# A change to a kernel

A Trainium2 kernel in raw Bass. Each change is traced through the code before it is run; then its result is given, and at the end why.

## The inputs

From the reference program:

~~~python
kernel_name = 'mk_decoder_preln_d1_seqx_r8_1f55f2'
~~~

The reference program's inputs, by name, type and shape:

~~~text
x: float32 [4, 256, 256]
ctx_512: float32 [4, 1601, 64]
L0_attn_wq: float32 [2048, 256]
L0_attn_wk: float32 [512, 256]
L0_attn_wv: float32 [512, 256]
L0_attn_wo: float32 [256, 2048]
L0_xattn_Wq: float32 [256, 256]
L0_xattn_Wkv_expand: float32 [512, 64]
L0_xattn_Wout: float32 [256, 256]
L0_ffn_w_gate: float32 [256, 1024]
L0_ffn_w_up: float32 [256, 1024]
L0_ffn_w_down: float32 [1024, 256]
~~~

## The kernel

This version passes the check below. Parts that the changes do not touch are left out, as marked.

~~~python
from contextlib import ExitStack
import numpy as np
import concourse.bass as bass
from concourse import mybir
ALU = mybir.AluOpType
ACT = mybir.ActivationFunctionType
AX = mybir.AxisListType
F32 = mybir.dt.float32
F32R = mybir.dt.float32r
BF16 = mybir.dt.bfloat16
P = 128
B, S, D = 4, 256, 256
KT = D // P
TT = S // P
H, KV, HD = 32, 8, 64
R = H // KV
HALF = HD // 2
WIN = 32
QB = 32
NQB = S // QB
WK = QB + WIN
PAIRS = KV // 2
GROUPS = KV // 4
QG = GROUPS * R
RG = QG + GROUPS
XH, XD, L = 16, 16, 64
HG = XH * XD // P
HPT = P // XD
# ... lines 29 to 35 stand in the diff
EPS = 1e-5
MASKED = -1.0e37
LAG_T, LAG_V = 3, 4
# ... lines 39 to 56 stand in the diff
    if name in FFN_USES:
        n = FFN_ORDER.index((name, b))
        return NM + n % NF, n // NF
    return PLACE[name, b]
def cross_heads(j):
    if j < XU0:
        return [HPT * (j // 2) + j % 2 + 2 * k for k in range(4)]
    j -= XU0
    return [HPT * (j // 4) + 4 * (j // 2 % 2) + j % 2 + 2 * k for k in range(2)]
def build(nc, x, ctxT, wqk, wv, wo, xwq, xwk, xwv, xwo, wgu, wd, trig, masks, ident, rowmask, out):
    es = ExitStack()
    with es:
        def sb(name, shape, dt=F32):
            return es.enter_context(nc.sbuf_tensor(name, shape, dt))
        def sem(name):
            return es.enter_context(nc.semaphore(name))
        wqk_sb = sb("wqk_sb", [P, KT, RG, 2, P])
        wv_sb = sb("wv_sb", [P, KT, KV * HD])
        wo_sb = sb("wo_sb", [P, PAIRS, R, D])
        xwq_sb = sb("xwq_sb", [P, KT, D])
        xwk_sb = sb("xwk_sb", [L, D])
        xwv_sb = sb("xwv_sb", [L, D])
        xwo_sb = sb("xwo_sb", [P, HG, D])
        wgu_hi = sb("wgu_hi", [P, KT, 2, FC * 4, P], F32R)
        wgu_lo = sb("wgu_lo", [P, KT, 2, FC * 4, P], F32R)
# ... lines 82 to 93 stand in the diff
        moments = sb("moments", [P, 3, TT, 2])
        vareps = sb("vareps", [P, 3, TT])
        power = sb("power", [P, 1])
        rstd = sb("rstd", [P, 3, TT])
        xn = sb("xn", [P, TT, D])
        xnT = sb("xnT", [P, 2, KT, S])
        x3_hi = sb("x3_hi", [P, KT, S], F32R)
        x3_lo = sb("x3_lo", [P, KT, S], F32R)
        q2p = [t[:].rearrange("p k s -> p (k s)").rearrange("p (t g n) -> p t g n", t=TT, g=HG)
               for t in (x3_hi, x3_lo)]
        rope = sb("rope", [P, 2, 2, 2, S])
        qs = sb("qs", [P, PAIRS, NQB, R, QB])
        first_out = sb("first_out", [P, PAIRS, R, P])
        second_out = qs[:, :, 0:NQB // TT].rearrange("p c u r s -> p c (u r s)").rearrange("p c (r n) -> p c r n", r=R)
# ... lines 108 to 115 stand in the diff
        pT = sb("pT", [P, 2, 512])
        ctx_sb = sb("ctx_sb", [L, S])
        k2p = [sb("k2_hi", [P, HG, S], F32R), sb("k2_lo", [P, HG, S], F32R)]
        v2z = sb("v2z", [P, TT, XH, 2 * XD])
# ... lines 120 to 127 stand in the diff
        part = sb("part", [P, 4, S], BF16)
        wins = sb("wins", [P, 4, S], BF16)
        ps = es.enter_context(nc.psum_tensor("ps", [P, 8, 512], F32))
        s_ident = sem("s_ident")
        s_trig = sem("s_trig")
        s_masks = sem("s_masks")
# ... lines 134 to 136 left out
        s_wrest = [sem(f"s_w{n}") for n in ("wo", "xattn", "d")]
# ... lines 138 to 142 left out
        s_zero = sem("s_zero")
        s_cbf = sem("s_cbf")
        s_filled = [sem(f"s_filled{k}") for k in range(NM + NF)]
        s_drained = [sem(f"s_drained{k}") for k in range(NM + NF)]
        s_stats = sem("s_stats")
        s_mom = sem("s_mom")
        s_power = sem("s_power")
        s_var = sem("s_var")
        s_rstd = sem("s_rstd")
        s_xn = sem("s_xn")
        s_sums = sem("s_sums")
# ... lines 154 to 160 stand in the diff
        s_max = sem("s_max")
        s_sub = sem("s_sub")
        s_exp = sem("s_exp")
        s_sum = sem("s_sum")
        s_inv = sem("s_inv")
# ... lines 166 to 169 left out
        s_oT = sem("s_oT")
        s_k2hi = sem("s_k2hi")
        s_kx = sem("s_kx")
        s_k4 = sem("s_k4")
# ... lines 174 to 179 left out
        s_part = sem("s_part")
        s_wins = sem("s_wins")
        s_kept = sem("s_kept")
        s_out = sem("s_out")
        kx = nc.dram_tensor("kx", (2, P, HG * S), F32, kind="Internal").ap()
# ... lines 185 to 191 stand in the diff
            return bank(name, b).rearrange("p (t n) -> p t n", t=4)
        def wait_filled(eng, name, b):
            k, n = ring_use(name, b)
            eng.wait_ge(s_filled[k], n + 1)
        def wait_drained(eng, name, b):
            k, n = ring_use(name, b)
            eng.wait_ge(s_drained[k], n + 1)
        def before(b):
            return b - 1 if b else None
# ... lines 201 to 203 left out
            return s_drained[ring_use(name, b)[0]]
        def free_ring(eng, n):
            if (n - 3) % RG < GROUPS:
                eng.wait_ge(s_kd, GROUPS * ((n - 3) // RG) + (n - 3) % RG + 1)
# ... lines 208 to 214 stand in the diff
        @block.sync
        def _(sp):
            def v_blocks(b):
                for t in range(TT):
                    wait_drained(sp, f"v{t}", b)
                for j in range(P // QB):
                    for own in range(2):
                        at = (j + own) // (P // QB)
# ... lines 223 to 246 stand in the diff
            def load_x(b):
                return x[b].rearrange("(t p) d -> p t d", p=P)
            sp.dma_start(x_ln[:], load_x(0)).then_inc(s_xln, 16)
            sp.dma_start(ident_sb[:], ident).then_inc(s_ident, 16)
            for g in (QG, QG + 1):
                sp.dma_start(wqk_sb[:, :, g], wqk[:, :, g]).then_inc(s_wk, 16)
            sp.dma_start(trig_sb[:], trig).then_inc(s_trig, 16)
            sp.dma_start(rowmask_sb[:], rowmask).then_inc(s_masks, 16)
# ... lines 255 to 272 stand in the diff
            wait_filled(sp, "xv", None)
            sp.dma_start(ctx_sb[:], ctxT[1]).then_inc(s_ctx, 16)
            cross_keys(1)
            for b in range(B):
# ... lines 277 to 286 stand in the diff
                    v_blocks(b)
                if b + 2 < B:
                    wait_filled(sp, "xv", b)
                    sp.dma_start(ctx_sb[:], ctxT[b + 2]).then_inc(s_ctx, 16)
                if b + 1 < B:
                    cross_keys(b + 2)
                wait_drained(sp, "down", b)
                sp.dma_start(out[b].rearrange("(t p) d -> p t d", p=P), x_res[:]).then_inc(s_out, 16)
                if b + 1 < B:
                    sp.wait_ge(s_out, 16 * (b + 1))
                    sp.dma_start(x_res[:], load_x(b + 1)).then_inc(s_xres, 16)
            sp.wait_ge(s_out, 16 * B)
        @block.tensor
        def _(pe):
# ... lines 301 to 304 left out
            def transpose_norm(name, b, n):
                claim(name, b)
                o = half_banks(name, b)
                for t in range(TT):
                    mm = transpose_tile(o[:, :, t * P:(t + 1) * P], t, n)
                mm.then_inc(filled(name, b), 1)
            def transpose_tile(o, t, n):
                pe.wait_ge(s_xn, TT * (n - 1) + t + 1)
                for k in range(KT):
                    mm = pe.transpose(o[:, k, :], xn[:, t, k * P:(k + 1) * P], ident_sb[:])
                return mm
            def rope_group(name, b, g, halves=(0, 1)):
                if 0 in halves:
                    claim(name, b)
                o = half_banks(name, b)
                for half in halves:
                    for k in range(KT):
                        mm = pe.matmul(o[:, half, :], wqk_sb[:, k, g, half, :], xnT[:, 0, k, :],
                                       start=(k == 0), stop=(k == KT - 1))
                if 1 in halves:
                    mm.then_inc(filled(name, b), 1)
            def v_tile(name, b, t):
                claim(name, b)
                for k in range(KT):
                    mm = pe.matmul(bank(name, b), xnT[:, 0, k, t * P:(t + 1) * P], wv_sb[:, k, :],
                                   start=(k == 0), stop=(k == KT - 1))
                mm.then_inc(filled(name, b), 1)
            def unit_scores(b, i):
# ... lines 333 to 340 left out
                o = ps[:, BANK_S + i % 2, :]
                if i < NQB:
# ... lines 343 to 345 left out
                    at = 0 if i == 0 else WK
                    pe.matmul(o, ident_bf[:], mask_sb[:, at:at + WK].unsqueeze(1).broadcast_to([P, KV, WK]),
                              start=True, stop=False, skip_group_check=True)
                    for p in range(PAIRS):
                        mm = pe.matmul(o[:, p * P:(p + 1) * P], qs[:, p, i].rearrange("p r s -> p (r s)"),
                                       kd[:, p, :, i * QB:i * QB + WK], start=False, stop=(p == PAIRS - 1),
                                       skip_group_check=True)
# ... lines 353 to 373 stand in the diff
                for use in FFN_USES[-NF:]:
                    wait_drained(pe, use, b - 1)
            def unit_transpose(b, i):
                u = UNITS * b + i
# ... lines 378 to 382 left out
                for c in range(4):
                    mm = pe.transpose(ps[:, BANK_PT + i % 2, c * P:(c + 1) * P],
                                      prob[:, i % ND, c * P:(c + 1) * P], ident_sb[:])
                mm.then_inc(s_tr, 1)
            def unit_values(b, i):
                u = UNITS * b + i
                pe.wait_ge(s_pT, u + 1)
                pT_i = pT[:, i % 2, :].rearrange("p (c n) -> p c n", c=4)
# ... lines 391 to 403 stand in the diff
                        wait_drained(pe, "xv", before(b))
                        pe.wait_ge(s_oT, NQB * (b + 1))
                    if j == XU0:
                        pe.wait_ge(s_o2T, TT * b + 1)
                    tile = 0 if j < XU0 else 1
                    heads = cross_heads(j)
                    g = heads[0] // HPT
                    for kt in range(tile + 1):
                        for k, h in enumerate(heads):
                            quad = h % HPT // 2
                            o = ps[32 * quad:32 * quad + 32, BANK_O, :].rearrange("p (g s) -> p g s", g=HG)
                            mm = pe.matmul(o[:, g, tile * P:(tile + 1) * P], v2z[:, kt, h, :],
                                           pT_i[:, k * (tile + 1) + kt, :], start=(h % 2 == 0 and kt == 0),
                                           stop=(h % 2 == 1 and kt == tile), skip_group_check=True)
                mm.then_inc(s_av, 1)
            def window_out(b, t, pair):
                use = f"wo{t}"
                if pair == 0:
                    claim(use, b)
                    pe.wait_ge(s_oT, NQB * b + NQB // TT * (t + 1))
                    if b == 0 and t == 0:
                        pe.wait_ge(s_wo, 16)
                for r in range(R):
                    mm = pe.matmul(half_banks(use, b)[:, 0, :], window_o[t][:, pair, r, :],
                                   wo_sb[:, pair, r, :], start=(pair == 0 and r == 0),
                                   stop=(pair == PAIRS - 1 and r == R - 1))
                if pair == PAIRS - 1:
                    mm.then_inc(filled(use, b), 1)
            def latent_kv(b, n):
                pe.wait_ge(s_ctx, 16 * n)
                claim("xk", b)
                for g in range(HG):
                    mm = pe.matmul(half_banks("xk", b)[:, g, :], xwk_sb[:, g * P:(g + 1) * P], ctx_sb[:],
                                   start=True, stop=True)
                mm.then_inc(filled("xk", b), 1)
                claim("xv", b)
                for t in range(TT):
                    mm = pe.matmul(half_banks("xv", b)[:, t, :], ctx_sb[:, t * P:(t + 1) * P], xwv_sb[:],
                                   start=True, stop=True)
# ... lines 443 to 448 stand in the diff
                wait_drained(pe, f"ln2{t}", b)
                if b == 0 and t == 0:
                    pe.wait_ge(s_xw, 16 * 2)
                for g in range(HG):
                    for k in range(KT):
                        mm = pe.matmul(quarter_banks(f"xq{t}", b)[:, g, :], xwq_sb[:, k, g * P:(g + 1) * P],
                                       xnT[:, 1, k, t * P:(t + 1) * P], start=(k == 0), stop=(k == KT - 1))
                mm.then_inc(filled(f"xq{t}", b), 1)
            def cross_out(b, t):
                pe.wait_ge(s_o2T, TT * b + t + 1)
                claim(f"out{t}", b)
                for g in range(HG):
                    mm = pe.matmul(half_banks(f"out{t}", b)[:, 0, :], o2T[:, g, t * P:(t + 1) * P],
                                   xwo_sb[:, g, :], start=(g == 0), stop=(g == HG - 1))
                mm.then_inc(filled(f"out{t}", b), 1)
            def gate_up(b, c, j):
                for w, name in enumerate(("gate", "up")):
# ... lines 466 to 469 left out
                    for n, (wp, xp, k, m) in enumerate(by_hi + by_lo):
                        if xp is x3_lo and use == "gate00":
                            wait_drained(pe, "ln3", b)
                        mm = pe.matmul(half_banks(use, b)[:, m, :], wp[:, k, w, c * 4 + 2 * j + m, :],
                                       xp[:, k, :], start=(n == 0), stop=(xp is x3_lo and k == KT - 1),
                                       skip_group_check=True)
                    mm.then_inc(filled(use, b), 1)
            def down(b, c):
                if c == 0:
                    claim("down", b)
                    if b == 0:
                        pe.wait_ge(s_wd, 16)
                for j in range(4):
                    pe.wait_ge(s_kept, 4 * (FC * b + c) + j + 1)
                    for t in range(TT):
                        mm = pe.matmul(half_banks("down", b)[:, t, :], hidden[:, c, j, t * P:(t + 1) * P],
                                       wd_sb[:, c * 4 + j, :], start=(c == 0 and t == 0 and j == 0),
                                       stop=(c == FC - 1 and j == 3), skip_group_check=True)
                if c == FC - 1:
                    mm.then_inc(filled("down", b), 1)
            def batch(b, more):
                for i in range(HEAD, NQB + LAG_V):
# ... lines 492 to 495 left out
                    if i == NQB + LAG_V - 1 and more:
                        transpose_norm("ln1", b, 3 * b + 2)
                    if i >= NQB:
                        window_out(b, 0, pair=i - NQB)
                    if i >= LAG_V:
                        unit_values(b, i - LAG_V)
                n = 3 * b + (3 if more else 2)
                if more:
                    wait_drained(pe, "ln1", b)
                    v_tile("v0", b, 0)
                window_out(b, 1, pair=0)
                cross_norm(b, 0, n)
                window_out(b, 1, pair=1)
                cross_q(b, 0)
                for p in range(2, PAIRS):
                    window_out(b, 1, pair=p)
                if more:
                    v_tile("v1", b, 1)
                    rope_group("k0", b, QG)
                cross_norm(b, 1, n)
                if more:
                    rope_group("k1", b, QG + 1)
                cross_q(b, 1)
                for i in range(XU + LAG_V):
                    if i in X_FILL and more:
                        rope_group(f"q{X_FILL[i]}", b, X_FILL[i])
                    if i < XU:
                        unit_scores(b, NQB + i)
                    if LAG_T <= i < XU + LAG_T:
                        unit_transpose(b, NQB + i - LAG_T)
                    if i >= LAG_V:
                        unit_values(b, NQB + i - LAG_V)
                    if i == OUT0_AT:
# ... lines 529 to 534 stand in the diff
                    pe.wait_ge(s_wlo, WCHUNKS)
                pe.wait_ge(s_x3hi, b + 1)
                for c in range(FC):
                    for j in range(2):
                        gate_up(b, c, j)
                if more:
                    unit_scores(b + 1, 0)
                    latent_kv(b, b + 2)
                down(b, 0)
                if more:
                    unit_scores(b + 1, 1)
                    unit_scores(b + 1, 2)
                down(b, 1)
            pe.wait_ge(s_ident, 16)
            transpose_norm("ln1", None, 1)
            wait_drained(pe, "ln1", None)
            pe.wait_ge(s_wk, 16 * GROUPS)
            rope_group("k0", None, QG)
            rope_group("k1", None, QG + 1)
            pe.wait_ge(s_wv, 16)
            v_tile("v0", None, 0)
            v_tile("v1", None, 1)
            for g in range(QG):
                pe.wait_ge(s_wq[g // 2], 16)
                rope_group(f"q{g}", None, g)
            pe.wait_ge(s_xkv, 16 * 2)
            latent_kv(None, 1)
            pe.wait_ge(s_cbf, 2)
            pe.wait_ge(s_zero, 2)
            for i in range(HEAD):
                unit_scores(0, i)
            for b in range(B):
                batch(b, b + 1 < B)
        @block.vector
        def _(dve):
# ... lines 570 to 583 left out
            def normalise(src, which, n, t, prior=None):
# ... lines 585 to 587 left out
                dve.tensor_scalar(xn[:, t, :], src[:, t, :], moments[:, which, t, 0:1],
                                  rstd[:, which, t:t + 1], ALU.subtract, ALU.mult).then_inc(s_xn, 1)
            def rope_group(name, b, n):
                wait_filled(dve, name, b)
                if n > 2:
                    free_ring(dve, n)
                src = half_banks(name, b)
                t = rope[:, (n - 1) % 2]
                dve.tensor_tensor(t[:, 0], src, trig_sb[:, 0:1, :].broadcast_to([P, 2, S]), ALU.mult)
                for at in (0, 64):
                    here = slice(64 - at, P - at)
                    ins = dve.tensor_tensor(t[at:at + 64, 1], src[here],
                                            trig_sb[here, 1:2, :].broadcast_to([64, 2, S]), ALU.mult)
                ins.then_inc(drained(name, b), 1)
            def unit_shape(i):
                return dict(g=8 if i < NQB else (4 if i - NQB < XU0 else 2))
            def unit_max(b, i):
                u = UNITS * b + i
                g = unit_shape(i)["g"]
                src = ps[:, BANK_S + i % 2, :].rearrange("p (g k) -> p g k", g=g)
# ... lines 608 to 615 left out
                dve.tensor_tensor(prob[:, i % ND, :].rearrange("p (g k) -> p g k", g=g), src,
                                  mx[:, i % ND, 0:g].unsqueeze(2).broadcast_to([P, g, 512 // g]),
                                  ALU.subtract).then_inc(s_sub, 1)
            def unit_sum(b, i):
# ... lines 620 to 622 left out
                if i < NQB:
                    dve.tensor_reduce(total[:, i % ND, 0:g],
                                      prob[:, i % ND, :].rearrange("p (g k) -> p g k", g=g),
# ... lines 626 to 636 left out
            def sparsify(b, c):
# ... lines 638 to 650 left out
                dve.tensor_tensor(wins[:, 1, :], part[:, 1, :], b01, ALU.subtract)
                dve.tensor_tensor(wins[:, 2, :], b23, part[:, 2, :], ALU.subtract)
                dve.tensor_tensor(wins[:, 3, :], part[:, 3, :], b23, ALU.add).then_inc(s_wins, 1)
                dve.wait_ge(s_wins, n)
                for j, (op, least) in enumerate(((ALU.is_ge, 2.0), (ALU.is_ge, 1.0), (ALU.is_ge, 0.0),
# ... lines 656 to 658 left out
            def add_out(b):
                wait_filled(dve, "down", b)
                dve.tensor_tensor(x_res[:], half_banks("down", b), x_res[:], ALU.add)\
                   .then_inc(drained("down", b), 1)
            def queries_rest(b, t):
                dve.wait_ge(s_q2hi, TT * b + t + 1)
                dve.scalar_tensor_tensor(q2p[1][:, t], quarter_banks(f"xq{t}", b)[:, 0:HG, :], XD ** -0.5,
                                         q2p[0][:, t].bitcast(F32), ALU.mult, ALU.subtract)\
                   .then_inc(drained(f"xq{t}", b), 1)
            def keys_rest(b):
# ... lines 669 to 672 left out
                dve.tensor_tensor(k2p[1][:], half_banks("xk", b), k2p[0][:].bitcast(F32), ALU.subtract)\
                   .then_inc(drained("xk", b), 1)
            def next_group(name, b, k):
                rope_group(name, b, RG * (b + 1) + k)
            def batch(b, more):
                for i in range(HEAD, NQB + LAG_V):
# ... lines 679 to 682 left out
                if more:
# ... lines 684 to 686 left out
                    for t in range(TT):
                        normalise(x_ln, 0, 3 * b + 2, t, ("ln3", b - 1) if b else ("ln1", None))
                dve.wait_ge(s_xres, 16 * (b + 1))
                n = 3 * b + (3 if more else 2)
                for t in range(TT):
                    row_moments(x_res, 1, n, t, "wo", b)
                    normalise(x_res, 1, n, t, ("ln1", b) if more else ("ln3", b - 1))
                    if t == 0:
                        queries_rest(b, 0)
                if more:
                    next_group("k0", b, 1)
                    next_group("k1", b, 2)
                queries_rest(b, 1)
                for i in range(XU + LAG_V):
# ... lines 701 to 704 left out
                    if i in X_FILL and more:
                        next_group(f"q{X_FILL[i]}", b, 3 + X_FILL[i])
                    if i == OUT0_AT + 1:
                        row_moments(x_res, 2, n + 1, 0, "out", b)
                    if i == OUT0_AT + 2:
# ... lines 710 to 715 stand in the diff
                if more:
                    next_group("q7", b, 10)
                for j in range(2):
                    chunk_values(b, 0, j)
# ... lines 720 to 722 left out
                if more:
                    unit_max(b + 1, 0)
                sparsify(b, 1)
                if more:
                    keys_rest(b)
                    for i in range(1, HEAD):
# ... lines 729 to 732 left out
            dve.memset(kd[:, :, :, 0:WIN], 0.0).then_inc(s_zero, 1)
# ... lines 734 to 739 left out
            dve.tensor_copy(ident_bf[:], ident_sb[:]).then_inc(s_cbf, 1)
            dve.wait_ge(s_trig, 16)
            for g in range(GROUPS):
                rope_group(f"k{g}", None, g + 1)
            for g in range(QG):
# ... lines 745 to 751 stand in the diff
                unit_max(0, i)
                unit_sum(0, i - 1)
            for b in range(B):
                batch(b, b + 1 < B)
        @block.gpsimd
        def _(pool):
# ... lines 758 to 762 left out
            def rope_sums(name, b, n):
# ... lines 764 to 766 left out
                if name[0] == "q":
                    to = qs[:, 2 * (g // R):2 * (g // R) + 2, :, g % R, :]
                    cos, sin = (t[:, k].rearrange("p c (u s) -> p c u s", s=QB) for k in (0, 1))
                else:
                    to = cos = t[:, 0]
                    sin = t[:, 1]
                pool.tensor_tensor(to, cos, sin, ALU.add).then_inc(s_sums, 1)
            def unit_norm(b, i):
                u = UNITS * b + i
                g = 8 if i < NQB else (4 if i - NQB < XU0 else 2)
                pool.wait_ge(s_inv, u + 1)
                p = prob[:, i % ND, :].rearrange("p (g k) -> p g k", g=g)
                pool.tensor_tensor(p, p, inv[:, i % ND, 0:g].unsqueeze(2).broadcast_to([P, g, 512 // g]),
# ... lines 780 to 794 stand in the diff
                inverse_root(1, n, (0,))
                inverse_root(1, n, (1,))
                if more:
                    next_group(b, "k0", 1)
                    next_group(b, "k1", 2)
                for i in range(XU + LAG_V):
                    if 1 <= i <= XU:
                        unit_norm(b, NQB + i - 1)
                    if i in X_FILL and more:
# ... lines 804 to 823 stand in the diff
        def _(act):
            def copy_norm(name, b, which):
                wait_filled(act, name, b)
                act.activation(xnT[:, which], half_banks(name, b), ACT.Copy)\
                   .then_inc(drained(name, b), 1)
            def v_copy(name, b, t):
                wait_filled(act, name, b)
                act.activation(v_sb[:, t, :], bank(name, b), ACT.Copy).then_inc(drained(name, b), 1)
            def keys(G, n):
                act.wait_ge(s_sums, n)
                for e in range(2):
                    ins = act.activation(kd[:, 2 * G:2 * G + 2, e, WIN:], rope[:, (n - 1) % 2, 0], ACT.Copy,
                                         scale=rowmask_sb[:, HPT + e:HPT + e + 1])
                ins.then_inc(s_kd, 1)
            def cross_norm(b, t):
                wait_filled(act, f"ln2{t}", b)
                act.activation(xnT[:, 1, :, t * P:(t + 1) * P], quarter_banks(f"ln2{t}", b)[:, 0:KT, :], ACT.Copy)\
                   .then_inc(drained(f"ln2{t}", b), 1)
            def cross_queries(b, t):
                wait_filled(act, f"xq{t}", b)
                act.activation(q2p[0][:, t], quarter_banks(f"xq{t}", b)[:, 0:HG, :], ACT.Copy,
                               scale=XD ** -0.5).then_inc(s_q2hi, 1)
            def unit_exp(b, i):
                u = UNITS * b + i
                if i < NQB:
                    act.wait_ge(s_sub, NQB * b + i + 1)
                    act.activation(prob[:, i % ND, :], prob[:, i % ND, :], ACT.Exp, scale=HD ** -0.5)\
# ... lines 851 to 856 left out
                for h in range(g):
                    ins = act.activation(prob[:, i % ND, h * k:(h + 1) * k],
                                         ps[:, BANK_S + i % 2, h * k:(h + 1) * k], ACT.Exp,
                                         bias=mx[:, i % ND, h:h + 1], accum_out=total[:, i % ND, h:h + 1])
                ins.then_inc(s_exp, 1)
            def unit_pT(b, i):
                u = UNITS * b + i
                act.wait_ge(s_tr, u + 1)
                if u >= 2:
                    act.wait_ge(s_av, u - 1)
                act.activation(pT[:, i % 2, :], ps[:, BANK_PT + i % 2, :], ACT.Copy).then_inc(s_pT, 1)
# ... lines 868 to 876 stand in the diff
                act.activation(o2T[:, :, tile], ps[:, BANK_O, :].rearrange("p (g s) -> p g s", g=HG)[:, :, tile],
                               ACT.Copy).then_inc(s_o2T, 1)
            def latent_kv(b):
                wait_filled(act, "xk", b)
                if b is not None:
                    act.wait_ge(s_kx, 32 * (b + 1))
                act.activation(k2p[0][:], half_banks("xk", b), ACT.Copy).then_inc(s_k2hi, 1)
                wait_filled(act, "xv", b)
                src = half_banks("xv", b).rearrange("p t (h e d) -> p t h e d", h=XH // 2, e=2)
                for e in range(2):
                    for t in range(TT):
# ... lines 888 to 895 stand in the diff
                act.activation(hidden[:, c, 2 * j:2 * j + 2, :], half_banks(use, b), ACT.Silu)\
                   .then_inc(drained(use, b), 1)
            def magnitudes(b, c, j):
                wait_drained(act, f"up{c}{j}", b)
# ... lines 900 to 903 left out
            def batch(b, more):
                for i in range(HEAD, NQB + LAG_V):
                    if i == NQB + LAG_V - 1 and more:
                        copy_norm("ln1", b, 0)
                    if LAG_T <= i < NQB + LAG_T:
                        unit_pT(b, i - LAG_T)
                    if i >= LAG_V:
# ... lines 911 to 918 stand in the diff
                    cross_norm(b, t)
                    cross_queries(b, t)
                    if more:
                        if t == 0:
                            v_copy("v1", b, 1)
                        else:
                            keys(0, RG * (b + 1) + 1)
                for i in range(XU + LAG_T):
                    if i >= LAG_T:
                        unit_pT(b, NQB + i - LAG_T)
                    if i < XU:
# ... lines 930 to 937 stand in the diff
                wait_filled(act, "ln3", b)
                act.activation(x3_hi[:], half_banks("ln3", b), ACT.Copy).then_inc(s_x3hi, 1)
                for c in range(FC):
                    for j in range(2):
# ... lines 942 to 944 left out
                if more:
                    unit_exp(b + 1, 0)
                    latent_kv(b)
                    for i in range(1, HEAD):
                        unit_exp(b + 1, i)
                    wait_filled(act, "down", b)
            copy_norm("ln1", None, 0)
            act.wait_ge(s_masks, 32)
# ... lines 953 to 958 stand in the diff
                unit_exp(0, i)
            for b in range(B):
                batch(b, b + 1 < B)
def constants():
    inv_freq = (1.0 / np.float32(10000.0) ** (np.arange(0, HD, 2, dtype=np.float32) / np.float32(HD)))
    angle = np.arange(S, dtype=np.float32)[:, None] * inv_freq.astype(np.float32)[None, :]
    cos, sin = np.cos(angle).T, np.sin(angle).T
    trig = np.tile(np.stack([cos, sin], axis=1), (4, 1, 1)).astype(np.float32)
    trig[P // 2:, 1] *= -1
    q, k = np.arange(QB)[:, None], np.arange(WK)[None, :]
    hidden = (k > WIN + q) | (k < q)
    first = hidden | (k < WIN)
    later = np.arange(P)[None, :] > np.arange(P)[:, None]
    masks = np.concatenate([np.tile(first, (R, 1)), np.tile(hidden, (R, 1)), later], axis=1)
    masks = np.where(masks, MASKED, 0.0).astype(np.float32)
    heads = np.arange(P)[:, None] // XD == np.arange(HPT)[None, :]
    of_pair = np.arange(P)[:, None] // QB % 2 == np.arange(2)[None, :]
    rowmask = np.concatenate([heads, of_pair], axis=1).astype(np.float32)
    return trig, masks, np.eye(P, dtype=np.float32), rowmask
def kernel(x, ctx_512, L0_attn_wq, L0_attn_wk, L0_attn_wv, L0_attn_wo, L0_xattn_Wq, L0_xattn_Wkv_expand,
           L0_xattn_Wout, L0_ffn_w_gate, L0_ffn_w_up, L0_ffn_w_down):
    import concourse.bacc as bacc
    from concourse.bass_utils import run_bass_kernel_spmd
    a = np.asarray
    q = a(L0_attn_wq).reshape(GROUPS, 2, 2, R, 2, HALF, D).transpose(6, 0, 3, 1, 4, 2, 5).reshape(D, QG, 2, P)
    k = a(L0_attn_wk).reshape(GROUPS, 2, 2, 2, HALF, D).transpose(5, 0, 1, 3, 2, 4).reshape(D, GROUPS, 2, P)
# ... lines 985 to 998 stand in the diff
        "wd": a(L0_ffn_w_down).reshape(FC, P, 4, D).transpose(1, 0, 2, 3).reshape(P, FC * 4, D),
        "trig": trig, "masks": masks, "ident": ident, "rowmask": rowmask,
    }
    nc = bacc.Bacc("TRN2", target_bir_lowering=False, num_devices=1, dynamic_dma_scratch_size=4096)
    args, feeds = {}, {}
    for name, v in arrays.items():
        feeds[f"in_{name}"] = np.ascontiguousarray(v)
        args[name] = nc.dram_tensor(f"in_{name}", v.shape, F32, kind="ExternalInput").ap()
    args["out"] = nc.dram_tensor("out_0", (B, S, D), F32, kind="ExternalOutput").ap()
# ... lines 1008 to 1010 left out
~~~

## The check

Each version is built for the chip and then run in the instruction-level simulator with its race detector on. The run must end, and the outputs must be finite and agree with the reference within bounds. A version can fail by a data race, a semaphore race, a deadlock, NaN or inf, wrong values, a read of memory that it has not written, or a refusal by the build. The simulator fills memory that was never written with NaN and refuses most reads of bytes that still belong to an earlier tile.

## Change 1, to the kernel above

~~~diff
--- before.py
+++ after.py
@@ -29,7 +29,7 @@
 XU0, XU1 = 4, 8
 XU = XU0 + XU1
 WCHUNKS = 8
-RAW = 4
+EARLY = 6
 UNITS = NQB + XU
 FF = 1024
 FC = FF // (4 * P)
@@ -39,18 +39,19 @@
 V_BLOCKS = 16 * 2 * 2 * (P // QB)
 ND = 4
 HEAD = 3
-X_FILL = {1: 0, 3: 1, 5: 2, 7: 3, 9: 4, 12: 5, 14: 6}
+X_FILL = {1: 0, 3: 1, 5: 2, 7: 3, 9: 4, 12: 5}
 OUT0_AT = 10
-BANK_S, BANK_PT, BANK_O, BANK_M = 0, 2, 4, 5
+BANK_S, BANK_PT, BANK_O, BANKS_M = 0, 2, 4, (6, 7, 5)
 NM = 3
 NF = 3
-NEXT_USES = ["ln1", "k0", "k1", "v0", "v1", "q0", "q1", "q2", "q3", "q4", "q5", "q6", "q7", "xk", "xv"]
-USES = [("wo0", 0), ("ln1", 1), ("v0", 2), ("wo1", 0), ("ln20", 1), ("xq0", 2), ("v1", 1), ("k0", 2), ("ln21", 0),
-        ("k1", 1), ("xq1", 2), ("q0", 0), ("q1", 1), ("q2", 2), ("q3", 0), ("q4", 1), ("out0", 2), ("q5", 0), ("q6", 1),
-        ("out1", 2), ("q7", 0), ("ln3", 1), ("xk", 2), ("xv", 0), ("down", 1)]
+NEXT_USES = [("ln1", 0), ("k0", 1), ("k1", 2), ("v0", 0), ("v1", 1), ("q0", 2), ("q1", 0), ("q2", 1), ("q3", 2), ("q4", 0),
+             ("q5", 1), ("q6", 2), ("q7", 0), ("xk", 2), ("xv", 1)]
+USES = [("wo0", 0), ("ln1", 1), ("v0", 1), ("wo1", 0), ("ln20", 2), ("xq0", 1), ("v1", 2), ("k0", 1), ("ln21", 0),
+        ("k1", 2), ("xq1", 0), ("q0", 1), ("q1", 2), ("q2", 0), ("q3", 1), ("q4", 2), ("out0", 0), ("q5", 1), ("out1", 0),
+        ("q6", 2), ("q7", 1), ("ln3", 0), ("xk", 2), ("xv", 1), ("down", 0)]
 FFN_USES = [f"{w}{c}{j}" for c in range(FC) for j in range(2) for w in ("gate", "up")]
-ORDER = [(u, None, n % NM) for n, u in enumerate(NEXT_USES)]
-ORDER += [(u, b, k) for b in range(B) for u, k in USES if b + 1 < B or u not in NEXT_USES]
+ORDER = [(u, None, k) for u, k in NEXT_USES]
+ORDER += [(u, b, k) for b in range(B) for u, k in USES if b + 1 < B or u not in dict(NEXT_USES)]
 PLACE = {(u, b): (k, sum(o[2] == k for o in ORDER[:n])) for n, (u, b, k) in enumerate(ORDER)}
 FFN_ORDER = [(u, b) for b in range(B) for u in FFN_USES]
 def ring_use(name, b):
@@ -82,12 +83,10 @@
         wd_sb = sb("wd_sb", [P, FC * 4, D])
         trig_sb = sb("trig_sb", [P, 2, S])
         mask_sb = sb("mask_sb", [P, 2 * WK + P], BF16)
-        mask_f = sb("mask_f", [P, 2 * WK + P])
         ident_sb = sb("ident_sb", [P, P])
         ident_bf = sb("ident_bf", [P, P], BF16)
         rowmask_sb = sb("rowmask_sb", [P, HPT + 2])
         wcols = KT * 2 * FC * 4 * P // WCHUNKS
-        raw = sb("raw", [P, RAW, wcols])
         x_ln = sb("x_ln", [P, TT, D])
         x_res = sb("x_res", [P, TT, D])
         stats = sb("stats", [P, 3, TT, 6])
@@ -108,8 +107,9 @@
         window_o = [first_out[:], second_out]
         kd = sb("kd", [P, PAIRS, 2, WIN + S])
         v_sb = sb("v_sb", [P, TT, KV * HD])
-        vb = sb("vb", [P, P // QB, TT, PAIRS, 2 * HD])
+        vb = sb("vb", [P, P // QB, TT, PAIRS, HD])
         prob = sb("prob", [P, ND, 512])
+        mask_f = prob[:, 0, 0:2 * WK + P]
         mx = sb("mx", [P, ND, 8])
         total = sb("total", [P, ND, 8])
         inv = sb("inv", [P, ND, 8])
@@ -120,8 +120,9 @@
         o2T = sb("o2T", [P, HG, S])
         with nc.sbuf_tensor("work", [P, 16, S], F32) as work:
             pass
-        k4 = sb("k4", [P, HPT // 2, HG, S], F32R)
         q4 = sb("q4", [P, TT, HPT // 2, HG, P], F32R)
+        k4 = sb("k4", [P, HPT // 2, 2, HG, S], F32R)
+        raw = work[:].rearrange("p (c k) s -> p c (k s)", c=WCHUNKS)
         hidden = work[:, 0:4 * FC, :].rearrange("p (c j) s -> p c j s", c=FC)
         mag = work[:, 4 * FC:4 * FC + 4, :]
         beats = work[:, 4 * FC + 4:4 * FC + 7, :].bitcast(BF16).rearrange("p a (b s) -> p (a b) s", b=2)
@@ -154,7 +155,7 @@
         s_kd = sem("s_kd")
         s_vb = sem("s_vb")
         s_x3hi = sem("s_x3hi")
-        s_wraw = [sem(f"s_wraw{k}") for k in range(RAW)]
+        s_wraw = [sem(f"s_wraw{k}") for k in range(WCHUNKS // 2)]
         s_whi = sem("s_whi")
         s_wlo = sem("s_wlo")
         s_score = sem("s_score")
@@ -185,7 +186,7 @@
         qx = nc.dram_tensor("qx", (2, TT, P, HG * P), F32, kind="Internal").ap()
         def bank(name, b):
             k, _ = ring_use(name, b)
-            return ps[:, BANK_M + k if k < NM else BANK_PT + k - NM, :]
+            return ps[:, BANKS_M[k] if k < NM else BANK_PT + k - NM, :]
         def half_banks(name, b):
             return bank(name, b).rearrange("p (t n) -> p t n", t=2)
         def quarter_banks(name, b):
@@ -208,7 +209,6 @@
             else:
                 eng.wait_ge(s_sums, n - 2)
         flat = lambda w: w.rearrange("p k w c n -> p (k w c n)")
-        wgu_c = [flat(wgu)[:, c * wcols:(c + 1) * wcols] for c in range(WCHUNKS)]
         hi_c = [flat(wgu_hi[:])[:, c * wcols:(c + 1) * wcols] for c in range(WCHUNKS)]
         lo_c = [flat(wgu_lo[:])[:, c * wcols:(c + 1) * wcols] for c in range(WCHUNKS)]
         block = es.enter_context(nc.Block())
@@ -223,24 +223,27 @@
                         for e in range(2):
                             src = v_sb[j * QB:(j + 1) * QB, 0:TT - at, :].rearrange("p t (c e d) -> p (t c) e d", e=2, d=HD)
                             to = 64 * e + WIN * (1 - own)
-                            dst = vb[to:to + QB, (j + own) % (P // QB), at:, :, e * HD:(e + 1) * HD]
+                            dst = vb[to:to + QB, (j + own) % (P // QB), at:]
                             sp.dma_start(dst.rearrange("p t c d -> p (t c) d"), src[:, :, e, :]).then_inc(s_vb, 16)
             def cross_keys(n):
                 wait_drained(sp, "xk", n - 2 if n > 1 else None)
                 for part in range(2):
                     sp.dma_start(kx[part], k2p[part][:].bitcast(F32).rearrange("p g s -> p (g s)")).then_inc(s_kx, 16)
                 sp.wait_ge(s_kx, 32 * n)
-                if n > 1:
-                    wait_filled(sp, "down", n - 2)
-                for c in range(4):
-                    sp.dma_start(k4[c::4].bitcast(F32).rearrange("p i g s -> p i (g s)"),
-                                 kx[c // 2].rearrange("(i m) n -> m i n", m=2 * XD)).then_inc(s_k4, 16)
+                for e in range(2):
+                    for c in range(4):
+                        sp.dma_start(k4[64 * e + c:64 * e + 64:4, :, e].rearrange("p i g s -> p i (g s)").bitcast(F32),
+                                     kx[c // 2].rearrange("(i e d) n -> e d i n", e=2, d=XD)[e]).then_inc(s_k4, 16)
             def cross_queries(b, t):
                 n = TT * b + t + 1
                 wait_drained(sp, f"xq{t}", b)
                 for part in range(2):
                     sp.dma_start(qx[part, t], q2p[part][:, t].bitcast(F32).rearrange("p g n -> p (g n)")).then_inc(s_qx, 16)
                 sp.wait_ge(s_qx, 32 * n)
+                if b:
+                    wait_filled(sp, "down", b - 1)
+                else:
+                    sp.wait_ge(s_wlo, WCHUNKS)
                 for c in range(4):
                     sp.dma_start(q4[c::4, t].bitcast(F32).rearrange("p i g n -> p i (g n)"),
                                  qx[c % 2, t].rearrange("(i m) n -> m i n", m=2 * XD)).then_inc(s_q4[t], 16)
@@ -255,18 +258,19 @@
             sp.dma_start(wv_sb[:], wv).then_inc(s_wv, 16)
             for g in range(0, QG, 2):
                 sp.dma_start(wqk_sb[:, :, g:g + 2], wqk[:, :, g:g + 2]).then_inc(s_wq[g // 2], 16)
-            sp.dma_start(mask_f[:], masks).then_inc(s_masks, 16)
+            sp.dma_start(mask_f, masks).then_inc(s_masks, 16)
             sp.dma_start(xwk_sb[:], xwk).then_inc(s_xkv, 16)
             sp.dma_start(xwv_sb[:], xwv).then_inc(s_xkv, 16)
             sp.dma_start(ctx_sb[:], ctxT[0]).then_inc(s_ctx, 16)
             sp.dma_start(x_res[:], load_x(0)).then_inc(s_xres, 16)
+            for c in range(WCHUNKS // 2):
+                sp.dma_start(raw[:, 2 * c:2 * c + 2, :].rearrange("p c n -> p (c n)"),
+                             flat(wgu)[:, 2 * c * wcols:(2 * c + 2) * wcols]).then_inc(s_wraw[c], 16)
             sp.dma_start(wo_sb[:], wo).then_inc(s_wo, 16)
             sp.dma_start(xwq_sb[:], xwq).then_inc(s_xw, 16)
             sp.dma_start(xwo_sb[:], xwo).then_inc(s_xw, 16)
             sp.wait_ge(s_zero, 2)
             v_blocks(None)
-            for c in range(RAW):
-                sp.dma_start(raw[:, c, :], wgu_c[c]).then_inc(s_wraw[c], 16)
             sp.dma_start(wd_sb[:], wd).then_inc(s_wd, 16)
             sp.wait_ge(s_xn, TT)
             sp.dma_start(x_ln[:], load_x(1)).then_inc(s_xln, 16)
@@ -277,10 +281,6 @@
                 if b + 2 < B:
                     sp.wait_ge(s_xn, TT * (3 * b + 2))
                     sp.dma_start(x_ln[:], load_x(b + 2)).then_inc(s_xln, 16)
-                if b == 0:
-                    for c in range(RAW, WCHUNKS):
-                        sp.wait_ge(s_wlo, c - RAW + 1)
-                        sp.dma_start(raw[:, c % RAW, :], wgu_c[c]).then_inc(s_wraw[c % RAW], 16)
                 for t in range(TT):
                     cross_queries(b, t)
                 if b + 1 < B:
@@ -353,21 +353,20 @@
                 else:
                     j = i - NQB
                     if j == 0:
-                        pe.wait_ge(s_k4, 64 * (b + 1))
+                        pe.wait_ge(s_k4, 128 * (b + 1))
                         pe.wait_ge(s_q4[0], 64 * (b + 1))
                     if j == XU0:
                         pe.wait_ge(s_q4[1], 64 * (b + 1))
                     tile = 0 if j < XU0 else 1
                     heads = cross_heads(j)
-                    n, e, keys = len(heads), heads[0] % 2, (tile + 1) * P
-                    half = slice(64 * e, 64 * e + 64)
+                    n, g, keys = len(heads), heads[0] // HPT, (tile + 1) * P
+                    pairs = [h % HPT // 4 * 2 + h % 2 for h in heads[::2]]
                     pe.matmul(o.rearrange("p (g k) -> p g k", g=n)[:, :, tile * P:keys], ident_bf[:],
                               mask_sb[:, 2 * WK:].unsqueeze(1).broadcast_to([P, n, P]), start=True, stop=False,
                               skip_group_check=True)
-                    for k, h in enumerate(heads):
-                        g, pair = h // HPT, h % HPT // 2
-                        mm = pe.matmul(o[:, k * keys:(k + 1) * keys], q4[half, tile, pair, g, :],
-                                       k4[half, pair, g, 0:keys], start=False, stop=(k == n - 1),
+                    for k, pair in enumerate(pairs):
+                        mm = pe.matmul(o[:, 2 * k * keys:2 * (k + 1) * keys], q4[:, tile, pair, g, :],
+                                       k4[:, pair, :, g, 0:keys], start=False, stop=(2 * k + 2 == n),
                                        skip_group_check=True)
                 mm.then_inc(s_score, 1)
             def ffn_banks_free(b):
@@ -391,13 +390,17 @@
                 if i < NQB:
                     if i == 0:
                         pe.wait_ge(s_vb, V_BLOCKS * (b + 1))
+                        wait_drained(pe, "xk", before(b))
                         if b:
                             pe.wait_ge(s_o2T, TT * b)
                     else:
                         pe.wait_ge(s_oT, NQB * b + i)
                     for p in range(PAIRS):
-                        mm = pe.matmul(ps[:, BANK_O, p * P:(p + 1) * P], vb[:, i % (P // QB), i // (P // QB), p, :], pT_i[:, p, :],
-                                       start=True, stop=True)
+                        for e in range(2):
+                            half, at = slice(64 * e, 64 * e + 64), 64 * (p % 2)
+                            mm = pe.matmul(ps[at:at + 64, BANK_O + e, p // 2 * P:(p // 2 + 1) * P],
+                                           vb[half, i % (P // QB), i // (P // QB), p, :], pT_i[half, p, :],
+                                           start=True, stop=True, skip_group_check=True)
                 else:
                     j = i - NQB
                     if j == 0:
@@ -443,6 +446,8 @@
                 mm.then_inc(filled("xv", b), 1)
             def cross_norm(b, t, n):
                 claim(f"ln2{t}", b)
+                if t == 0:
+                    pe.wait_ge(s_oT, NQB * (b + 1))
                 transpose_tile(quarter_banks(f"ln2{t}", b)[:, 0:KT, :], t, n).then_inc(filled(f"ln2{t}", b), 1)
             def cross_q(b, t):
                 claim(f"xq{t}", b)
@@ -529,6 +534,7 @@
                         cross_out(b, 0)
                 cross_out(b, 1)
                 if more:
+                    rope_group("q6", b, 6)
                     rope_group("q7", b, 7)
                 transpose_norm("ln3", b, 3 * b + (4 if more else 3))
                 if b == 0:
@@ -710,6 +716,8 @@
                         normalise(x_res, 2, n + 1, 0, ("ln21", b))
                 row_moments(x_res, 2, n + 1, 1, "out", b)
                 normalise(x_res, 2, n + 1, 1)
+                if more:
+                    next_group("q6", b, 9)
                 dve.wait_ge(s_x3hi, b + 1)
                 dve.tensor_tensor(x3_lo[:], half_banks("ln3", b), x3_hi[:].bitcast(F32), ALU.subtract)\
                    .then_inc(drained("ln3", b), 1)
@@ -745,7 +753,7 @@
                 rope_group(f"q{g}", None, GROUPS + g + 1)
                 if g == QG // 2:
                     dve.wait_ge(s_masks, 32)
-                    dve.tensor_copy(mask_sb[:], mask_f[:]).then_inc(s_cbf, 1)
+                    dve.tensor_copy(mask_sb[:], mask_f).then_inc(s_cbf, 1)
             keys_rest(None)
             unit_max(0, 0)
             for i in range(1, HEAD):
@@ -780,15 +788,15 @@
                                    ALU.mult).then_inc(s_norm, 1)
             def split_weights(c):
                 pool.wait_ge(s_whi, c + 1)
-                pool.tensor_tensor(lo_c[c], raw[:, c % RAW, :], hi_c[c].bitcast(F32), ALU.subtract)\
+                pool.tensor_tensor(lo_c[c], raw[:, c, :], hi_c[c].bitcast(F32), ALU.subtract)\
                     .then_inc(s_wlo, 1)
             def next_group(b, name, k):
                 rope_sums(name, b, RG * (b + 1) + k)
             def batch(b, more):
                 for i in range(NQB):
                     unit_norm(b, i)
-                    if b == 0 and i >= NQB - RAW:
-                        split_weights(i - NQB + RAW)
+                    if b == 0 and i < WCHUNKS - EARLY:
+                        split_weights(EARLY + i)
                 if more:
                     inverse_root(0, 3 * b + 2)
                 n = 3 * b + (3 if more else 2)
@@ -804,20 +812,21 @@
                         next_group(b, f"q{X_FILL[i]}", 3 + X_FILL[i])
                     if i == OUT0_AT + 1:
                         inverse_root(2, n + 1, (0,))
-                    if b == 0 and RAW <= i < WCHUNKS:
-                        split_weights(i)
                 inverse_root(2, n + 1, (1,))
                 if more:
+                    next_group(b, "q6", 9)
                     next_group(b, "q7", 10)
             pool.memset(power[:], -0.5).then_inc(s_power, 1)
-            pool.memset(vb[:], 0.0).then_inc(s_zero, 1)
+            pool.memset(vb[:, 0, 0], 0.0)
+            pool.memset(k4[:].bitcast(F32), 0.0).then_inc(s_zero, 1)
             pool.wait_ge(s_power, 1)
             inverse_root(0, 1)
             for g in range(GROUPS):
                 rope_sums(f"k{g}", None, g + 1)
             for g in range(QG):
                 rope_sums(f"q{g}", None, GROUPS + g + 1)
-            pool.wait_ge(s_masks, 32)
+            for c in range(EARLY):
+                split_weights(c)
             for b in range(B):
                 batch(b, b + 1 < B)
         @block.scalar
@@ -868,9 +877,9 @@
             def unit_out(b, i):
                 act.wait_ge(s_av, UNITS * b + i + 1)
                 n = NQB // TT
-                act.activation(window_o[i // n][:, :, :, i % n * QB:(i % n + 1) * QB],
-                               ps[:, BANK_O, :].rearrange("p (c r s) -> p c r s", c=PAIRS, r=R), ACT.Copy)\
-                   .then_inc(s_oT, 1)
+                o = window_o[i // n][:, :, :, i % n * QB:(i % n + 1) * QB].rearrange("p (e c) r s -> p e c r s", e=2)
+                act.activation(o, ps[:, BANK_O:BANK_O + 2, 0:2 * P].rearrange("p e (c r s) -> p e c r s", c=PAIRS // 2, r=R),
+                               ACT.Copy).then_inc(s_oT, 1)
             def cross_outputs(b, t):
                 act.wait_ge(s_av, UNITS * b + NQB + (XU0, XU)[t])
                 tile = slice(t * P, (t + 1) * P)
@@ -888,8 +897,8 @@
                         ins = act.activation(v2z[:, t, e::2, e * XD:(e + 1) * XD], src[:, t, :, e, :], ACT.Copy)
                 ins.then_inc(drained("xv", b), 1)
             def round_weights(c):
-                act.wait_ge(s_wraw[c % RAW], 16 * (c // RAW + 1))
-                act.activation(hi_c[c], raw[:, c % RAW, :], ACT.Copy).then_inc(s_whi, 1)
+                act.wait_ge(s_wraw[c // 2], 16)
+                act.activation(hi_c[c], raw[:, c, :], ACT.Copy).then_inc(s_whi, 1)
             def gate(b, c, j):
                 use = f"gate{c}{j}"
                 wait_filled(act, use, b)
@@ -911,8 +920,6 @@
                         unit_out(b, i - LAG_V)
                     if i < NQB:
                         unit_exp(b, i)
-                    if b == 0 and 0 <= i - HEAD < RAW:
-                        round_weights(i - HEAD)
                 if more:
                     v_copy("v0", b, 0)
                 for t in range(TT):
@@ -930,8 +937,6 @@
                         unit_exp(b, NQB + i)
                     if i == 0 and more:
                         keys(1, RG * (b + 1) + 2)
-                    if b == 0 and RAW <= i < WCHUNKS:
-                        round_weights(i)
                     if i == XU0 + LAG_V - 1:
                         cross_outputs(b, 0)
                 cross_outputs(b, 1)
@@ -953,6 +958,8 @@
             for t in range(TT):
                 v_copy(f"v{t}", None, t)
                 keys(t, t + 1)
+            for c in range(WCHUNKS):
+                round_weights(c)
             act.wait_ge(s_zero, 2)
             latent_kv(None)
             for i in range(HEAD):
@@ -985,14 +992,16 @@
     by_k = lambda w: w.reshape(KT, P, *w.shape[1:]).swapaxes(0, 1)
     ffn = lambda w: by_k(a(w).reshape(D, FC, P, 4).transpose(0, 1, 3, 2).reshape(D, FC * 4, P))
     trig, masks, ident, rowmask = constants()
+    heads = np.array([HPT * g + 4 * (i // 2) + i % 2 + 2 * e for g in range(HG) for i in range(HPT // 2) for e in range(2)])
+    by_pair = (heads[:, None] * XD + np.arange(XD)[None, :]).reshape(-1)
     arrays = {
         "x": a(x),
         "ctxT": a(ctx_512)[:, :S].transpose(0, 2, 1),
         "wqk": by_k(np.concatenate([q, k], axis=1)),
         "wv": by_k(a(L0_attn_wv).T),
-        "wo": a(L0_attn_wo).T.reshape(PAIRS, 2, R, HD, D).transpose(1, 3, 0, 2, 4).reshape(P, PAIRS, R, D),
-        "xwq": by_k(a(L0_xattn_Wq).T),
-        "xwk": a(L0_xattn_Wkv_expand)[:D].T,
+        "wo": a(L0_attn_wo).T.reshape(2, 2, 2, R, HD, D).transpose(1, 4, 2, 0, 3, 5).reshape(P, PAIRS, R, D),
+        "xwq": by_k(a(L0_xattn_Wq)[by_pair].T),
+        "xwk": a(L0_xattn_Wkv_expand)[:D][by_pair].T,
         "xwv": a(L0_xattn_Wkv_expand)[D:].T,
         "xwo": by_k(a(L0_xattn_Wout).T),
         "wgu": np.stack([ffn(L0_ffn_w_gate), ffn(L0_ffn_w_up)], axis=2),
~~~

### Trace

1. The diff, hunk by hunk.
   - Constants: `RAW` goes and `EARLY = 6` appears. `q6` leaves `X_FILL`. Ring slots 0, 1, 2 map to banks 6, 7, 5.
   - SBUF: `mask_f` becomes a view of `prob`, and `vb` is halved. `q4` is allocated before `k4`, `k4` gains an `e` axis, and `raw` becomes a view of `work`.
   - Semaphores and helpers: `s_wraw` has four entries, `bank` uses `BANKS_M`, and `wgu_c` goes.
   - sync: new `vb` and `k4` destinations; the `down` wait moves from `cross_keys` to `cross_queries`; raw loads are issued early.
   - tensor: paired cross scores on 128 rows; window values in banks 4 and 5; extra `s_oT` and `xk` waits; `q6` late.
   - vector and gpsimd: `q6` late, weight splitting earlier, `k4` zeroed.
   - scalar: `unit_out` reads two banks, and all rounding comes before `latent_kv(None)`.
   - host: `wo`, `xwq` and `xwk` are permuted.

2. Ring places. In a batch, slot 2 serves `ln20, v1, k1, q2, q4, q6, xk`, which is also their issue order. Slot 0 serves `wo0, wo1, ln21, xq1, q0, q3, q... out0, out1, ln3, down`. The exact slot 0 list is `wo0, wo1, ln21, xq1, q2, out0, out1, ln3, down`. Correcting slot 2 from `USES`: `ln20, v1, k1, q1, q4, q6, xk`. In tensor order, `out1` precedes the late `q6` and `q7`, and `ln3` follows them. The table agrees.

3. Bank 5 is both ring slot 2 and `BANK_O + 1`. Could a window value matmul meet a ring user? At i=0 tensor has `wait_drained(pe, "xk", before(b))`, and `xk` is the last slot 2 use before the batch. The next slot 2 use is `ln20`, guarded by `pe.wait_ge(s_oT, NQB * (b + 1))`, by which point all eight `unit_out` reads are done. Closed in both directions.

4. Window values. For p=0..3 and e=0..1 the output is partitions 64*(p%2) onward, bank 4+e, columns (p//2)*128 onward. The Trainium skill's PSUM page warns about different row tiles writing one bank. Here row half e selects its own bank, so the halves never share one. `unit_out` places bank e, column block c at pair index 2e+c. `wo` splits kv=2p+e into (p//2, p%2, e) and transposes to (p%2, HD, e, p//2, R, D). These match.

5. `vb`. Without the zero half, each 64-row half holds a previous and an own 32-key block. For j=3, own=1 the destination is slot 0 with at=1, so the previous-key rows of slot 0, t=0 are never loaded. `pool.memset(vb[:, 0, 0], 0.0)` covers them, and sync waits `s_zero` before `v_blocks(None)`. Closed.

6. Cross scores. Head pair i holds heads 4*(i//2)+i%2 and that plus 2. `cross_heads(0)` = [0,2,4,6] gives `pairs` = [0,2], so output columns come as heads 0,2,4,6. `q4` row for (e,d,c) is 4*(16e+d)+c = 64e+4d+c, and `k4` row is 64e+c+4d. They agree. Widths are 2*128 for n=4 and 2*256 for n=2, so both fit 512 columns. The product contracts all 128 rows, so block e must be zero on the other 64 rows. The loads `k4[64 * e + c:64 * e + 64:4, :, e]` fill only the matching half. The zeros come solely from the one `pool.memset(k4[:].bitcast(F32), 0.0)`, and they must survive the whole run.

7. Where does `k4` lie? `work` is [P,16,256] F32, 16384 bytes per partition. It is opened and closed at once, so later tensors reuse its space. Formerly `k4` (4*2*256*4 = 8192 bytes) and `q4` (2*4*2*128*4 = 8192 bytes) filled it exactly, and the old `wait_filled(sp, "down", n - 2)` before the `k4` loads reflects that sharing. Now `q4` comes first with 8192 bytes, offsets 0 to 8191. `k4` is 4*2*2*256*4 = 16384 bytes, offsets 8192 to 24575. Its pairs 0 and 1, at 4096 bytes each, occupy 8192 to 16383, which is `work[:, 8:16]`.

8. Which names use `work[:, 8:16]`? `raw` chunk c is rows 2c and 2c+1, so chunks 4 to 7 do. `mag` is rows 8 to 11 and `beats` rows 12 to 14. Of `q4` and `k4`, only `q4` shares `hidden`. Is the overlap ordered at the start?
   - gpsimd runs `memset(power)`, `memset(vb[:, 0, 0])`, `memset(k4)` with no wait before them.
   - sync issues its initial loads and then the loop `for c in range(WCHUNKS // 2): sp.dma_start(raw[:, 2 * c:2 * c + 2, :] ...)`. Its c=2 and c=3 transfers write chunks 4 to 7.
   - `sp.wait_ge(s_zero, 2)` stands after that loop, and no wait stands before it in the printed initial sequence.

   The memset of `k4` and two raw DMAs therefore write the same bytes with no order between them. The two engines have separate streams, and the Trainium skill's architecture page says they synchronize only through semaphores. This does not close.

9. Does a later path show the same fault? `cross_keys(1)` waits for `xv` filled and `xk` drained. Scalar rounds all eight chunks before `latent_kv(None)`, so rounding reads are past. gpsimd still reads `raw[:, 6]` and `raw[:, 7]` in `split_weights(EARLY + i)` during batch 0, and the `k4` loads carry no `s_wlo` wait. The new `sp.wait_ge(s_wlo, WCHUNKS)` guards the `q4` loads but comes after `cross_keys(1)`. That is a second unordered pair.

10. In the FFN, `mag` and `beats` lie over pairs 0 and 1. `cross_keys(b + 2)` no longer waits for `down`, so its loads can meet those accesses. Even in a lucky order, the zero halves of pairs 0 and 1 hold raw weights and later `mag` and `beats` data. Nothing zeroes them again, so cross scores would be wrong.

11. Remaining places.
   - `mask_f` takes 2*64+128 = 256 of 512 columns in `prob` slot 0. `tensor_copy(mask_sb[:], mask_f)` precedes `unit_max(0, 0)` on vector, and `s_cbf` at 2 gates the scores, so scalar cannot reach that slot earlier.
   - `s_k4` rises 8*16 = 128 per batch and the wait is `128 * (b + 1)`.
   - `s_wraw[c // 2]` at 16 covers the paired load.
   - `split_weights` runs 0..5 and then 6, 7, reaching 8 for `s_wlo` in order. The `q4` wait on it depends on window `unit_norm` only, so no cycle appears.
   - `q6` is group count 9 and `q7` count 10 on both vector and gpsimd.
   - SBUF shrinks: 8 KiB from `raw`, 1 KiB from `mask_f` and 8 KiB from `vb`, against 8 KiB gained by `k4`.

12. Weighing. The layouts, ring and counts hold. The enlarged `k4` spills over the half of `work` used by `raw`, `mag` and `beats`. The first meeting is the startup memset against the raw DMAs, unordered on every schedule. The `split_weights` reads against the `k4` loads follow, then lost zeros would give wrong scores. The race is met first, so the forecast is a data race in SBUF.

Verdict before the run: it fails with a data race (chance of passing: 4 in 100).

### Result

The version failed with a data race.

~~~text
RaceCondition: Single-core race (core 0)
WRITE(work) without proper synchronization with prior op WRITE(k4) which is Pool instruction #7, but this WRITE is only synchronized with Pool instructions through #4. The current op is SDMA packets on HWDGE queue of SP (qSPDynamicHW) engines 0,1,2,3,4,5,6,7,8,9,10,11,12,13,14,15 (#18 on engine 0).
Prior Instruction I-4111 :  PL Memset out=[dt.float32@k4_set:[[4096, 128], [1, 4096]]] mode=Const constant=0  update:S[s_zero]++1
Current Instruction I-70 :  SP DMACopy out=[dt.float32@work_set+2048:[[4096, 128], [1, 1024]]] in=[dt.float32@in_wgu_set+2048:[[4096, 128], [1, 1024]]] queue=qSPDynamicHW mode=Copy oob_is_err=True cce_op=AluOpType.bypass single_packet=False ant_dge_precooked=True  update:S[s_wraw2]+=16
~~~

## Trying a fix

Step 8 found it. Pool instruction #7 is I-4111, `memset(k4)`; I-70 is the c=2 raw load, which increments `s_wraw2`. Pool is known only through #4. Steps 9 and 10 need `k4` separate too, so one placement outside `work` beats added waits; only `q4` may share.

~~~diff
--- before.py
+++ after.py
@@ -119,7 +119,7 @@
         v2z = sb("v2z", [P, TT, XH, 2 * XD])
         o2T = sb("o2T", [P, HG, S])
-        with nc.sbuf_tensor("work", [P, 16, S], F32) as work:
+        with nc.sbuf_tensor("q4", [P, TT, HPT // 2, HG, P], F32R) as q4:
             pass
-        q4 = sb("q4", [P, TT, HPT // 2, HG, P], F32R)
+        work = sb("work", [P, 16, S])
         k4 = sb("k4", [P, HPT // 2, 2, HG, S], F32R)
         raw = work[:].rearrange("p (c k) s -> p c (k s)", c=WCHUNKS)
~~~

`work` now starts at `q4` and stays reserved, so `k4`, `part` and `wins` follow its 16384 bytes. `q4` meets only `hidden` and raw chunks 0 to 3, guarded by `s_wlo` and `down`. The zeros of `k4` survive. Space grows 8192 bytes over the failing version but stays 1024 below the passing kernel. The main risk is a hidden fault in the new two-bank window values or in the late `q6`. Chance of passing: 83 in 100.

The patched version passed the check.

The pass confirms that `work`, kept allocated, takes `k4` clear of the startup loads. It also bears out the forecast that no hidden fault in the window values or `q6` stops the check; the patched version was not run on a chip. The patch cures the fault and adds no wait. It gives up 8192 bytes per partition of sharing with `k4`, and keeps the rest of the change. The printed lines show no other place to mend.

## Why change 1 failed

The deciding rule is that the engines run separate streams joined only by semaphores; it is in the Trainium skill's architecture page. Before the change `raw` had its own allocation, so no startup load touched `k4`, and the `down` wait in `cross_keys` guarded the bytes shared with the feed-forward views.

On a chip (not run) the results would be at risk in either order: a memset that lands after the loads can zero gate and up weights, and a load that lands after the memset destroys zeros that the 128-row cross scores need.

The trace in hindsight. The forecast was right. Steps 7 and 8 decided it, and of the two raw loads that step 8 left unordered against the memset, the one for c=2 is reported.

Steps 2, 10 and 11 each hold a false statement. Step 11 says the `q4` wait "depends on window `unit_norm` only". `split_weights` also waits `s_whi`, which needs `round_weights` and `s_wraw`. Those run at startup, so the no-cycle conclusion stands. Step 2 corrected its own lists.

Step 9 names reads of chunks 6 and 7. Chunks 4 and 5 are equally exposed, since the `k4` loads have no `s_wlo` wait; its ordering of the rounding reads leans partly on the left-out waits of `keys_rest`.

The second sentence of step 10, that the loads of `cross_keys(b + 2)` can meet the feed-forward accesses, is not borne out. Dropping the `down` wait leaves `wait_drained(sp, "xk", b)` in `cross_keys(b + 2)`. `keys_rest(b)` raises that count after `sparsify(b, 1)` on the same in-order engine, so in the printed lines those loads come after the `mag` and `beats` accesses of the batch. Its point about the lost zeros stands.

No run reached the unordered reads of step 9 or the lost zeros of step 10. The patched version has neither, because its `k4` lies outside `work`.

To carry over. When a change enlarges or reorders tensors laid over a released region, recompute every byte offset against each view of that region, and find what orders each overlapping pair of accesses of which one is a write, startup memsets and loads included; between engines, or between an engine and a DMA that another engine issues, that takes a semaphore.
